# A change to a kernel

A Trainium2 kernel in Tile. Each change is traced through the code before it is run; then its result is given, and at the end why.

## The inputs

From the reference program:

~~~python
kernel_name = 'mk_recurrent_d1_jaxref_r4_cfdb0b'
_drawn_inputs = setup_inputs
def setup_inputs(seed: int=0):
    np.random.seed(seed)
    _w = jnp.asarray
    def _L0_attn_setup():
        import jax, jax.numpy as jnp
        import numpy as np
        B, T, D, H = (4, 512, 256, 16)
        HD = D // H
        def l2_norm(x, eps=1e-12):
            return x / jnp.maximum(jnp.linalg.norm(x, axis=-1, keepdims=True), eps)
        key = jax.random.key(seed)
        ks = jax.random.split(key, 11)
        std = 0.02
        w = lambda k, shape: jax.random.normal(k, shape, jnp.float32) * std
        return dict(x=jax.random.normal(ks[0], (B, T, D), jnp.float32), Wq=w(ks[1], (D, D)), Wk=w(ks[2], (D, D)), Wv=w(ks[3], (D, D)), Wgamma=w(ks[4], (D, H)), Wf1=w(ks[5], (D, HD)), Wf2=w(ks[6], (HD, D)), Wog1=w(ks[7], (D, HD)), Wog2=w(ks[8], (HD, D)), norm_w=jnp.ones((D,), jnp.float32), Wo=w(ks[9], (D, D)))
    _L0_attn_in = _L0_attn_setup()
    def _L0_ffn_setup():
        import jax, jax.numpy as jnp
        import numpy as np
        B, S, D = (2, 512, 256)
        E, K, DFF = (8, 2, 4 * 256)
        EPS_GATE = 1e-08
        EPS_LN = 1e-05
        key = jax.random.key(seed)
        ks = jax.random.split(key, 4)
        scaled = lambda k, shape, fan: jax.random.normal(k, shape, jnp.float32) / np.sqrt(fan).astype(np.float32)
        return {'x': jax.random.normal(ks[0], (B, S, D), jnp.float32), 'Wg': scaled(ks[1], (D, E), D), 'bg': jnp.zeros((E,), jnp.float32), 'W1': scaled(ks[2], (E, D, DFF), D), 'b1': jnp.zeros((E, DFF), jnp.float32), 'W2': scaled(ks[3], (E, DFF, D), DFF), 'b2': jnp.zeros((E, D), jnp.float32), 'gamma': jnp.ones((D,), jnp.float32), 'beta': jnp.zeros((D,), jnp.float32)}
    _L0_ffn_in = _L0_ffn_setup()
    _d = {'L0_attn_x': _L0_attn_in['x'], 'L0_attn_Wq': _L0_attn_in['Wq'], 'L0_attn_Wk': _L0_attn_in['Wk'], 'L0_attn_Wv': _L0_attn_in['Wv'], 'L0_attn_Wgamma': _L0_attn_in['Wgamma'], 'L0_attn_Wf1': _L0_attn_in['Wf1'], 'L0_attn_Wf2': _L0_attn_in['Wf2'], 'L0_attn_Wog1': _L0_attn_in['Wog1'], 'L0_attn_Wog2': _L0_attn_in['Wog2'], 'L0_attn_norm_w': _L0_attn_in['norm_w'], 'L0_attn_Wo': _L0_attn_in['Wo'], 'L0_ffn_Wg': _L0_ffn_in['Wg'], 'L0_ffn_bg': _L0_ffn_in['bg'], 'L0_ffn_W1': _L0_ffn_in['W1'], 'L0_ffn_b1': _L0_ffn_in['b1'], 'L0_ffn_W2': _L0_ffn_in['W2'], 'L0_ffn_b2': _L0_ffn_in['b2'], 'L0_ffn_gamma': _L0_ffn_in['gamma'], 'L0_ffn_beta': _L0_ffn_in['beta']}
    _x0 = _d['L0_attn_x']
    _d['L0_attn_x'] = jax.random.normal(jax.random.fold_in(jax.random.key(seed), 1), (8, 512, 256), dtype=_x0.dtype)
    del _x0
    return _d
def setup_inputs(seed=0):
    import zlib
    import numpy as np
    out = dict(_drawn_inputs(seed))
    spreads = {'L0_attn_norm_w': (1.0, 0.2),
     'L0_ffn_bg': (0.0, 0.1),
     'L0_ffn_b1': (0.0, 0.365),
     'L0_ffn_b2': (0.0, 0.1),
     'L0_ffn_gamma': (1.0, 0.2),
     'L0_ffn_beta': (0.0, 0.404)}
    factors = {'L0_attn_Wgamma': 8.0,
     'L0_attn_Wf1': 8.0,
     'L0_attn_Wf2': 8.0,
     'L0_attn_Wog1': 8.0,
     'L0_attn_Wog2': 8.0}
    for name, (base, spread) in spreads.items():
        noise = np.random.default_rng([zlib.crc32(name.encode()), seed]).standard_normal(out[name].shape)
        drawn = base * np.exp(spread * noise) if base else spread * noise
        out[name] = jnp.asarray(drawn.astype(out[name].dtype))
    for name, factor in factors.items():
        out[name] = (out[name] * factor).astype(out[name].dtype)
    return out
~~~

## The kernel

This version passes the check below. Parts that the changes do not touch are left out, as marked.

~~~python
from contextlib import ExitStack
from itertools import zip_longest
import concourse.bass as bass
import concourse.tile as tile
from concourse import mybir
from concourse.masks import make_identity
from concourse._compat import with_exitstack
F32 = mybir.dt.float32
I32 = mybir.dt.int32
AF = mybir.ActivationFunctionType
ALU = mybir.AluOpType
AX = mybir.AxisListType
PSUM = bass.MemoryType.PSUM
DRAM = bass.MemoryType.DRAM
P = 128
NB = 64
# ... lines 17 to 22 stand in the diff
def recurrent_attn_moe_kernel(
    ctx: ExitStack,
    tc: tile.TileContext,
    x: bass.AP,
    Wq: bass.AP,
    Wk: bass.AP,
    Wv: bass.AP,
    Wgamma: bass.AP,
    Wf1: bass.AP,
# ... lines 32 to 45 left out
):
    nc = tc.nc
    B, T, D = x.shape
    H = Wgamma.shape[1]
    HD = D // H
    E, _, DFF = W1.shape
    KD = D // P
    NF = DFF // P
    NTB = T // NB
    NP = B * NB // P
    NT = NTB * NP
    HP = P // HD
    SB = HB * HD
    NSB = P // SB
    NX = 2 * NT * P // TS + E - 1
    assert B * H == P and KD == 2 and 2 * NB == P and B * NB == 512 and NP == 4
    assert len(CS) == NTB and NSB <= 4 and 2 * SB <= P
    const = ctx.enter_context(tc.tile_pool(name="const", bufs=1))
    dram = ctx.enter_context(tc.tile_pool(name="dram", bufs=1, space=DRAM))
    ps_c = ctx.enter_context(tc.tile_pool(name="ps_c", bufs=1, space=PSUM))
    ps_p = ctx.enter_context(tc.tile_pool(name="ps_p", bufs=4, space=PSUM))
    def bank(name):
        return ps_p.tile([P, 512], F32, tag="ps", name=name)
    ident = const.tile([P, P], F32, name="ident")
# ... lines 70 to 72 left out
    ones = const.tile([P, P], F32, name="ones")
    nc.gpsimd.memset(ones, 1.0)
    upper = const.tile([P, P], F32, name="upper")
    nc.gpsimd.affine_select(
        upper, ones, pattern=[[1, P]], base=0, channel_multiplier=-1,
# ... lines 78 to 86 left out
    xs_dram = dram.tile([NX * TS, D], F32, name="xs_dram")
    y_dram = dram.tile([NX * TS, D], F32, name="y_dram")
    kqd_d, g_d, og_d, v_d, fq_d, pc_d, kt_d, ro_d, o_d = ([] for _ in range(9))
    for s, C in enumerate(CS):
        for to, shape, name in (
            (kqd_d, [3, P, HD, NB], "kqd"),
            (g_d, [P, NB], "g"),
            (og_d, [HD, B * NB], "og"),
            (v_d, [B // 2, NB, 2, D], "v"),
# ... lines 96 to 109 stand in the diff
    gam_sb = const.tile([P, D], F32, name="gam_sb")
    bet_sb = const.tile([P, D], F32, name="bet_sb")
    bg_sb = const.tile([P, E], F32, name="bg_sb")
    sp = ctx.enter_context(tc.tile_pool(name="inner", bufs=2))
    PC = ps_c.tile([P, 4, 4, P], F32, name="PC")
    nc.vector.memset(PC, 0.0)
    def rows_of(ap, s, bb):
        return ap.rearrange("(c bb) t d -> bb t c d", bb=2)[bb, s * NB : (s + 1) * NB]
    prologue = ctx.enter_context(ExitStack())
    tokens = prologue.enter_context(tc.tile_pool(name="tokens", bufs=1, side="right"))
    xn = tokens.tile([P, NT, D], F32, name="xn")
    b1T = tokens.tile([P, E * NF], F32, name="b1T")
    projecting = ExitStack()
    setup = projecting.enter_context(tc.tile_pool(name="setup", bufs=2, side="right"))
    def load_weight(name, w, n):
        t = setup.tile([P, KD, n], F32, name=name, bufs=1)
# ... lines 126 to 133 stand in the diff
        xt = xn[:, s * NP : (s + 1) * NP]
        mv = setup.tile([P, NP, 2], F32, name="mv")
        for n in range(NP):
            st = setup.tile([P, 6], F32, name="st", bufs=4)
            nc.vector.bn_stats(st, xt[:, n])
            nc.vector.bn_aggr(mv[:, n], st)
        rstd = setup.tile([P, NP], F32, name="rstd")
        nc.scalar.activation(rstd, mv[:, :, 1], AF.Sqrt, bias=eps)
        nc.vector.reciprocal(rstd, rstd)
        for n in range(NP):
            nc.vector.tensor_scalar(
                xt[:, n], xt[:, n], mv[:, n, 0:1], rstd[:, n : n + 1],
                ALU.subtract, ALU.mult,
# ... lines 147 to 153 stand in the diff
        )
    wf2_sb = setup.tile([HD, D], F32, name="wf2_sb", bufs=1)
# ... lines 156 to 166 stand in the diff
    zero = const.tile([P, D], F32, name="zero")
    nc.gpsimd.memset(zero, 0.0)
    pg = bank("pg")
    def transposed(s):
        xT = setup.tile([P, KD, B * NB], F32, name="xT")
        for j in range(KD):
            pt = bank("pt")
            for n in range(NP):
                nc.tensor.transpose(
                    pt[:, n * P : (n + 1) * P], xn[:, s * NP + n, j * P : (j + 1) * P], ident
                )
            nc.scalar.copy(xT[:, j], pt)
        return xT
    def logits(s, xT):
        for n in range(NP):
            for j in range(KD):
                nc.tensor.matmul(
                    pg[:, (s * NP + n) * E : (s * NP + n + 1) * E],
                    xT[:, j, n * P : (n + 1) * P],
                    wg_sb[:, j],
                    start=(j == 0),
                    stop=(j == KD - 1),
                )
    def project(s, xT):
# ... lines 191 to 229 left out
        for n in range(0, NP, 2):
            pv = bank("pv")
            for k in range(2):
                for j in range(KD):
                    nc.tensor.matmul(
# ... lines 235 to 238 left out
                        stop=(j == KD - 1),
# ... lines 240 to 242 left out
            for bb in range(2):
                nc.scalar.dma_start(
                    v_d[s][n : n + 2, :, bb].rearrange("c t d -> t c d"),
                    st[bb * NB : (bb + 1) * NB].rearrange("p (c d) -> p c d", c=2),
                )
# ... lines 248 to 261 stand in the diff
        step = 1
        while step < NT:
            t = gp.tile(shape, F32, tag="sums", name="sums", bufs=2)
            nc.vector.tensor_copy(t[:, :step], sums[-1][:, :step])
            nc.vector.tensor_tensor(
                t[:, step:], sums[-1][:, step:], sums[-1][:, : NT - step], ALU.add
            )
            sums.append(t)
            step *= 2
        upto = sums[-1]
        before = gp.tile(shape, F32, name="before")
        nc.vector.tensor_tensor(before, upto, both, ALU.subtract)
        pr = ps_p.tile([P, 512], F32, tag="ps", name="pr")
# ... lines 275 to 296 left out
        base = gp.tile([P, E], F32, name="base")
# ... lines 298 to 306 left out
        for i, hot in enumerate((hot1, hot2)):
            at = gp.tile(shape, F32, tag="sums", name="at", bufs=2)
# ... lines 309 to 324 left out
        NFREE = free.shape[1]
        nth = gp.tile([P, NFREE], I32, name="nth")
        nc.gpsimd.iota(nth, [[P, NFREE]], base=0, channel_multiplier=1)
        nthf = gp.tile([P, NFREE], F32, name="nthf")
        nc.vector.tensor_copy(nthf, nth)
        shape = [P, NFREE, E]
# ... lines 331 to 345 left out
        nc.gpsimd.iota(first, [[TS, NX]], base=0, channel_multiplier=0)
        firstf = gp.tile([P, NX], F32, name="firstf")
        nc.vector.tensor_copy(firstf, first)
        tiles = [P, NX, E]
        past = gp.tile(tiles, F32, name="past")
        nc.vector.tensor_tensor(
            past,
            firstf.unsqueeze(2).to_broadcast(tiles),
            end.unsqueeze(1).to_broadcast(tiles),
            ALU.is_ge,
        )
        which = gp.tile([P, NX], F32, name="which")
# ... lines 358 to 363 stand in the diff
        nc.vector.tensor_copy(numberf, number)
        nc.vector.tensor_tensor(
            past,
            which.unsqueeze(2).to_broadcast(tiles),
            numberf.unsqueeze(1).to_broadcast(tiles),
            ALU.is_equal,
        )
        pick = [P, NX, NF, E]
# ... lines 372 to 379 left out
    def gate(gp, pg):
        if True:
            shape = [P, NT, E]
            def wide(t):
# ... lines 384 to 431 left out
        for to, what in moves:
# ... lines 433 to 440 left out
    def op(size):
        return 0.08 + size / 960
    def fetch(s):
        raw = sp.tile([P, 3, HD, NB], F32, tag="raw", name="raw", bufs=1)
        nc.sync.dma_start(
            raw.rearrange("p n k t -> p n (k t)"), kqd_d[s].rearrange("n p k t -> p n (k t)")
        )
        g = sp.tile([P, NB], F32, name="g")
        nc.sync.dma_start(g, g_d[s])
        made[s] = raw, g
    def turn_keys(s):
        raw, g = made[s]
        X = sp.tile([P, 3, NB, HD], F32, name="X", bufs=1)
        for m in (0, 2, 1):
            nc.scalar.copy(X[:, m], raw[:, m].rearrange("p k t -> p t k"))
        sq = scratch([NB, HD], "scratch_q", NB * HD)
        nc.scalar.activation(sq, X[:, 0], AF.Square)
        made[s] = X, g, sq
    def scratch(shape, tag, room):
        t = sp.tile([P, room], F32, tag=tag, name=tag, bufs=1)
        size = 1
        for m in shape:
            size *= m
        axes = "abcd"[: len(shape)]
        return t[:, :size].rearrange(
            f"p ({' '.join(axes)}) -> p {' '.join(axes)}", **dict(zip(axes, shape))
        )
    def paired(one, other):
        for a, b in zip_longest(one, other, fillvalue=None):
            cost = 0.0
            for f in (a, b):
                if f is not None:
                    f()
                    cost += f.cost
            yield cost
    class Do:
        def __init__(self, cost, f, *args):
            self.cost, self.f, self.args = cost, f, args
        def __call__(self):
            self.f(*self.args)
    def fine(s):
        C = CS[s]
        n = NB // C
        W = C + HD
# ... lines 485 to 495 left out
        Z = sp.tile([P, n, C, W], F32, name="Z", bufs=3)
# ... lines 497 to 502 left out
        fq = sp.tile([P, HD, n, 2, C], F32, tag="raw", name="fq", bufs=1)
        A = sp.tile([P, n, C, C], F32, name="A", bufs=1)
        FA = sp.tile([P, 2 * B, n, 2 * C], F32, name="FA")
        PcF = sp.tile([P, 2 * B, n], F32, name="PcF")
        pcs = sp.tile([P, HD, n], F32, name="pcs")
        step = X.rearrange("p n (c i) k -> p n i c k", i=C)
        def product(m, i, upto, tag):
            pr = scratch([n, upto, HD], tag, NB * HD)
# ... lines 511 to 518 left out
        def reduce_one():
            if sums:
                to, pr = sums.pop(0)
                nc.vector.tensor_reduce(to, pr, AX.X, ALU.add)
        for i in range(C):
            if i:
                nc.vector.tensor_tensor(
# ... lines 526 to 528 left out
                    ALU.mult,
                )
                reduce_one()
                nc.vector.tensor_tensor(dec[:, :, i], dec[:, :, i - 1], dc[:, :, i], ALU.mult)
                pr = product(0, i, i, "scratch_a")
                reduce_one()
                sums.append((A[:, :, i, :i], pr))
            pr = product(1, i, i + 1, "scratch_q")
# ... lines 537 to 543 stand in the diff
            nc.vector.tensor_tensor(
                aq, X[:, m], dec.rearrange("p c i k -> p (c i) k"), ALU.mult
            )
            reduce_one()
            nc.scalar.copy(
                fq[:, :, :, m].rearrange("p k c i -> p c i k"),
# ... lines 550 to 569 stand in the diff
            nc.vector.tensor_tensor(
                pr,
                Z[:, :, l, l:].unsqueeze(2).to_broadcast([P, n, l, w]),
                A[:, :, l, :l].unsqueeze(3).to_broadcast([P, n, l, w]),
                ALU.mult,
# ... lines 575 to 588 stand in the diff
            yield Do(cost, product, l, w)
            yield Do(cost, add, l)
    def fine_cost(s):
        C = CS[s]
        n = NB // C
        return (
            8 * op(NB * HD)
            + C * op(n * HD)
# ... lines 597 to 632 stand in the diff
    def by_state(s, c):
        C = CS[s]
        FA, PcF = made[s][:2]
        S = now["S"]
        for m in range(4):
            for q in range(4):
                for b in range(NSB):
                    lo = b * SB
# ... lines 641 to 657 left out
    def store_chunks():
        for store in pending:
            store()
        pending.clear()
    def last(s, c):
        return s == NTB - 1 and c == NB // CS[s] - 1
    def add_v(s, c):
        C = CS[s]
        if c % 2 == 0:
            now["RO"] = cp[0].tile([P, 2, 2 * D], F32, name="RO")
        RO = now["RO"]
        ro = RO[:, c % 2]
        shape = "p (m b v) -> p m b v"
# ... lines 671 to 698 stand in the diff
                    )
    def renew():
        S = cp[0].tile([P, 4, 4, SB], F32, name="S")
        for h in range(HB):
            at = slice(h * HD, (h + 1) * HD)
            nc.vector.scalar_tensor_tensor(
                S.rearrange(flat)[:, :, at],
                p4.rearrange(flat)[:, :, at],
# ... lines 707 to 711 left out
        now["S"] = S
    def parts(s):
        n = NB // CS[s]
        if s < NTB - 2:
            return [(0, n)]
        if s == NTB - 2:
            return [(0, n // 2), (n // 2, n)]
        return [(0, n // 2), (n // 2, n * 3 // 4), (n * 3 // 4, n)]
# ... lines 720 to 765 stand in the diff
            w1 = mp.tile([P, KD, DFF], F32, name="w1")
# ... lines 767 to 775 stand in the diff
                xs, xs_dram[t * TS : (t + 1) * TS].rearrange("(n p) d -> p n d", p=P)
            )
            return xs
        def turn(xs):
            pt = bank("pt").rearrange("p (j t) -> p j t", j=KD)
            for j in range(KD):
                for n in range(TS // P):
                    nc.tensor.transpose(
                        pt[:, j, n * P : (n + 1) * P], xs[:, n, j * P : (j + 1) * P], ident
                    )
            xT = mp.tile([P, KD, TS], F32, name="xT_s")
# ... lines 787 to 797 stand in the diff
            hs = []
            for f in range(0, NF, 2):
                ph = bank("ph").rearrange("p (k t) -> p k t", k=2)
                h = mp.tile([P, 2, TS], F32, name="h", bufs=6)
                hs.append(h)
                for k in range(2):
                    for j in range(KD):
                        nc.tensor.matmul(
                            ph[:, k],
                            w1[:, j, (f + k) * P : (f + k + 1) * P],
                            xT[:, j],
                            start=(j == 0),
                            stop=(j == KD - 1),
                        )
                for k in range(2):
                    nc.scalar.activation(
# ... lines 814 to 821 stand in the diff
            if t + 1 < NX:
                xT = turn(xs)
# ... lines 824 to 830 stand in the diff
                        hs[f // 2][:, f % 2, n * P : (n + 1) * P],
                        w2[:, f],
                        start=False,
                        stop=(f == NF - 1),
# ... lines 835 to 859 stand in the diff
        nc.vector.bn_aggr(mv[:, i], st)
    def deviation(fp, mv):
        r = fp.tile([P, 2, NP], F32, name="r", bufs=4)
        nc.scalar.activation(r[:, 0], mv[:, :, 1], AF.Sqrt, bias=eps)
        yield 0.5
        nc.vector.reciprocal(r[:, 0], r[:, 0])
        nc.vector.scalar_tensor_tensor(r[:, 1], mv[:, :, 0], -1.0, r[:, 0], ALU.mult, ALU.mult)
        return r
    def normed(t, i, r):
# ... lines 869 to 900 stand in the diff
            for k in range(2):
# ... lines 902 to 926 stand in the diff
                nc.vector.tensor_tensor(o[:, i : i + 2], o[:, i : i + 2], sgs[i // 2], ALU.mult)
# ... lines 928 to 944 stand in the diff
        for i in range(0, NP, 2):
            po = bank("po").rearrange("p (n d) -> p n d", n=2)
            for k in range(2):
                for j in range(KD):
                    nc.tensor.matmul(
                        po[:, k], zTs[i // 2][:, k, j], wo_sb[:, j],
                        start=(j == 0), stop=(j == KD - 1),
                    )
            nc.vector.tensor_tensor(g[:, i : i + 2], po, g[:, i : i + 2], ALU.mult)
# ... lines 954 to 964 stand in the diff
    nw_sb = setup.tile([P, KD], F32, name="nw_sb", bufs=1)
    for j in range(KD):
        nc.sync.dma_start(nw_sb[:, j : j + 1], norm_w[j * P : (j + 1) * P].unsqueeze(1))
    for j in range(KD):
        nc.vector.tensor_scalar_mul(wo_sb[:, j], wo_sb[:, j], nw_sb[:, j : j + 1])
    WAIT = "nothing to do yet"
    class Work:
        def __init__(self, lanes):
            self.lanes = lanes
            self.queue = []
            self.credit = 0.0
            self.turn = 0
        def spend(self, share):
            self.credit += share
            waiting = 0
            while self.queue and self.credit > 0 and waiting < self.lanes:
                self.turn = (self.turn + 1) % min(self.lanes, len(self.queue))
                cost = next(self.queue[self.turn], None)
                if cost is None:
                    self.queue.pop(self.turn)
                elif cost is WAIT:
                    waiting += 1
                else:
                    self.credit -= cost
                    waiting = 0
            if not self.queue or waiting:
                self.credit = 0.0
    def both(share, other):
        for _ in range(8):
            inner.spend(share / 8)
            beside.spend(other / 8)
    late = ExitStack()
    def everything_else():
        for s in range(1, NTB):
            xT = transposed(s)
            yield 1.0
            yield from project(s, xT)
        projecting.close()
        prologue.close()
        with tc.tile_pool(name="moe", bufs=2, side="right") as mp:
            yield from experts(mp)
# ... lines 1006 to 1062 stand in the diff
                if not last(s, c):
# ... lines 1064 to 1089 stand in the diff
    late.close()
_INS = [
    'L0_attn_x', 'L0_attn_Wq', 'L0_attn_Wk', 'L0_attn_Wv', 'L0_attn_Wgamma', 'L0_attn_Wf1',
    'L0_attn_Wf2', 'L0_attn_Wog1', 'L0_attn_Wog2', 'L0_attn_norm_w', 'L0_attn_Wo', 'L0_ffn_Wg',
# ... lines 1094 to 1096 left out
def kernel(**inputs):
# ... lines 1098 to 1104 left out
    for name in _INS:
        a = _np.ascontiguousarray(inputs[name])
        arrays[f"in_{name}_dram"] = a
        args.append(nc.dram_tensor(f"in_{name}_dram", a.shape, _mybir.dt.from_np(a.dtype), kind="ExternalInput").ap())
    for i, (shape, dtype) in enumerate(_OUTS):
        dt = _mybir.dt.from_np(_np.dtype(dtype))
        args.append(nc.dram_tensor(f"out_{i}_dram", shape, dt, kind="ExternalOutput").ap())
# ... lines 1112 to 1116 left out
~~~

## The check

Each version is built for the chip and then run in the instruction-level simulator with its race detector on. The run must end, and the outputs must be finite and agree with the reference within bounds. A version can fail by a data race, a semaphore race, a deadlock, NaN or inf, wrong values, a read of memory that it has not written, or a refusal by the build. The simulator fills memory that was never written with NaN and refuses most reads of bytes that still belong to an earlier tile. Tile gives a tile its slot at its first write; tiles of one tag take their slots in the order in which the code first writes them, while other ready work may be reordered; a deadlock over slots is found when the kernel is built.

## Change 1, to the kernel above

~~~diff
--- before.py
+++ after.py
@@ -17,6 +17,7 @@
 CS = [16, 16, 16, 16, 16, 16, 16, 16]
 HB = 4
 EARLY = 50.0
+LEAD = 10.0
 PART = 0.85
 TS = 256
 @with_exitstack
@@ -96,14 +97,16 @@
             (fq_d, [P, HD, 2 * NB], "fq"),
             (pc_d, [P, HD, NB // C], "pc"),
             (kt_d, [NB, P, HD], "kt"),
-            (ro_d, [B // 2, NB // C, 2 * C, 2 * D], "ro"),
-            (o_d, [P, NB, HD], "o"),
+            (ro_d, [B // 2, 2 * C, NB // C, 2 * D], "ro"),
+            (o_d, [NB, B, D], "o"),
         ):
             to.append(dram.tile(shape, F32, name=f"{name}_{s}"))
     share = const.tile([P, 2, NT], F32, name="share")
     slot = const.tile([P, 2, NT], I32, name="slot")
     free = const.tile([P, NX * TS // P - 2 * NT], I32, name="free")
     owner = const.tile([P, NX], I32, name="owner")
+    owned = const.tile([P, NX], F32, name="owned")
+    b2_sb = const.tile([E, D], F32, name="b2_sb")
     bias = const.tile([P, NX, NF], F32, name="bias")
     wo_sb = const.tile([P, KD, D], F32, name="wo_sb")
     wog2_sb = const.tile([HD, D], F32, name="wog2_sb")
@@ -126,8 +129,8 @@
         nc.sync.dma_start(t, w.rearrange("(j p) n -> p j n", p=P))
         return t
     def load_tokens(s):
-        for bb in range(2):
-            nc.sync.dma_start(
+        for bb, queue in enumerate((nc.sync, nc.scalar)):
+            queue.dma_start(
                 xn[bb * NB : (bb + 1) * NB, s * NP : (s + 1) * NP], rows_of(x, s, bb)
             )
     def norm(s):
@@ -147,7 +150,9 @@
             )
     wfg_sb = setup.tile([P, KD, 64 + HD], F32, name="wfg_sb", bufs=1)
     nc.gpsimd.memset(wfg_sb, 0.0)
-    load_tokens(0)
+    wg_sb = load_weight("wg_sb", Wg, E)
+    for s in range(NTB):
+        load_tokens(s)
     for lo, w in ((0, Wf1), (32, Wgamma), (64, Wog1)):
         nc.sync.dma_start(
             wfg_sb[:, :, lo : lo + HD], w.rearrange("(j p) n -> p j n", p=P)
@@ -156,11 +161,7 @@
     nc.sync.dma_start(wf2_sb, Wf2)
     wk_sb = load_weight("wk_sb", Wk, D)
     wq_sb = load_weight("wq_sb", Wq, D)
-    wg_sb = load_weight("wg_sb", Wg, E)
-    load_tokens(1)
     wv_sb = load_weight("wv_sb", Wv, D)
-    for s in range(2, NTB):
-        load_tokens(s)
     nc.sync.dma_start(bg_sb, bg.partition_broadcast(P))
     b1r = setup.tile([E * NF, P], F32, name="b1r", bufs=1)
     nc.sync.dma_start(b1r, b1.rearrange("e (f p) -> (e f) p", p=P))
@@ -248,14 +249,12 @@
             yield 1.8
     for s in range(NTB):
         norm(s)
-        xT = transposed(s)
-        logits(s, xT)
-        if s == 0:
-            for _ in project(s, xT):
-                pass
-            pb = bank("pb")
-            nc.tensor.transpose(pb[:, : E * NF], b1r, ident[: E * NF, : E * NF])
-            nc.vector.tensor_copy(b1T, pb[:, : E * NF])
+        logits(s, transposed(s))
+    for _ in project(0, transposed(0)):
+        pass
+    pb = bank("pb")
+    nc.tensor.transpose(pb[:, : E * NF], b1r, ident[: E * NF, : E * NF])
+    nc.vector.tensor_copy(b1T, pb[:, : E * NF])
     def route(gp, wide, hot1, hot2, both):
         shape = [P, NT, E]
         sums = [both]
@@ -358,6 +357,11 @@
         nc.vector.tensor_reduce(which, past, AX.X, ALU.add)
         nc.vector.tensor_scalar_min(which, which, float(E - 1))
         nc.vector.tensor_copy(owner, which)
+        lane = gp.tile([P, 1], I32, name="lane")
+        nc.gpsimd.iota(lane, [[1, 1]], base=0, channel_multiplier=1)
+        lanef = gp.tile([P, 1], F32, name="lanef")
+        nc.vector.tensor_copy(lanef, lane)
+        nc.vector.tensor_scalar(owned, which, lanef, None, ALU.is_equal)
         number = gp.tile([P, E], I32, name="number")
         nc.gpsimd.iota(number, [[1, E]], base=0, channel_multiplier=0)
         numberf = gp.tile([P, E], F32, name="numberf")
@@ -537,7 +541,6 @@
             sums.append((Z[:, :, : i + 1, i], pr))
             yield op(n * HD) + 5 * op(n * (i + 1) * HD)
         nc.vector.tensor_copy(pcs.rearrange("p k c -> p c k"), dec[:, :, C - 1])
-        nc.sync.dma_start(pc_d[s], pcs)
         reduce_one()
         for m, tag in ((0, "scratch_a"), (1, "scratch_o")):
             aq = scratch([NB, HD], tag, NB * HD)
@@ -550,20 +553,29 @@
                 aq.rearrange("p (c i) k -> p c i k", i=C),
             )
             yield 1.5 * op(NB * HD)
-        nc.sync.dma_start(fq_d[s], fq.rearrange("p k c a i -> p k (c a i)"))
-        nc.sync.dma_start(
-            FA.rearrange("p g c i -> p g (c i)"),
-            fq_d[s].rearrange("(g h) k x -> (h k) g x", h=HP),
-        )
-        nc.sync.dma_start(PcF, pc_d[s].rearrange("(g h) k c -> (h k) g c", h=HP))
-        if s + 1 < NTB:
-            fetch(s + 1)
-        made[s] = FA, PcF, Z, A
+        made[s] = FA, PcF, Z, A, fq, pcs
+    def hand_over(s, l):
+        C = CS[s]
+        if l == C - 2:
+            _, _, _, _, fq, pcs = made[s]
+            nc.sync.dma_start(fq_d[s], fq.rearrange("p k c a i -> p k (c a i)"))
+            nc.sync.dma_start(pc_d[s], pcs)
+        if l == C * 3 // 4:
+            FA, PcF = made[s][:2]
+            nc.sync.dma_start(
+                FA.rearrange("p g c i -> p g (c i)"),
+                fq_d[s].rearrange("(g h) k x -> (h k) g x", h=HP),
+            )
+            nc.sync.dma_start(PcF, pc_d[s].rearrange("(g h) k c -> (h k) g c", h=HP))
+            if s + 1 < NTB:
+                fetch(s + 1)
+        if l == C * 3 // 8 and s + 1 < NTB:
+            turn_keys(s + 1)
     def solve(s, lo, hi, tag):
         C = CS[s]
         n = hi - lo
         W = C + HD
-        Z, A = (t[:, lo:hi] for t in made[s][2:])
+        Z, A = (t[:, lo:hi] for t in made[s][2:4])
         kept = {}
         def product(l, w):
             pr = kept[l] = scratch([n, l, w], tag, NB * HD)
@@ -575,14 +587,14 @@
             )
         def add(l):
             nc.vector.tensor_tensor(Z[:, :, :l, l:], Z[:, :, :l, l:], kept.pop(l), ALU.add)
-            if l == C // 2 and lo == 0 and s + 1 < NTB:
-                turn_keys(s + 1)
+            if lo == 0:
+                hand_over(s, l)
             if l == 1 and hi == NB // C:
                 nc.sync.dma_start(
                     kt_d[s].rearrange("t p k -> p t k"),
                     made[s][2].rearrange("p c j w -> p (c j) w")[:, :, C:],
                 )
-                load_chunks(s, 0)
+                solved.append(s)
         for l in range(C - 1, 0, -1):
             w = W - l
             cost = op(n * l * w)
@@ -597,36 +609,41 @@
             + sum(5 * op(n * (i + 1) * HD) for i in range(C))
             + sum(2 * op(n * l * (C + HD - l)) for l in range(1, C))
         )
-    made = {}
+    made, solved = {}, []
     GC = 2
     vz, cp, pending = [], [], []
     now = {}
+    groups = [(s, c) for s, C in enumerate(CS) for c in range(0, NB // C, GC)]
     def open_chain(pool):
         cp.append(pool)
-        now["loads"] = 0
         for i in range(2):
             t = pool.tile([P, GC, 2 * D], F32, name=f"vz{i}", bufs=1)
-            nc.gpsimd.memset(t, 0.0)
+            nc.vector.memset(t, 0.0)
             vz.append(t)
+        for s, c in groups[:2]:
+            load_values(s, c)
     def begin_chain():
         S = cp[0].tile([P, 4, 4, SB], F32, name="S")
         nc.vector.memset(S, 0.0)
         now["S"] = S
-    def load_chunks(s, c):
+    def load_values(s, c):
         C = CS[s]
-        VZ = vz[now["loads"] % 2]
-        now["loads"] += 1
-        KT = cp[0].tile([P, GC, 2 * D], F32, name="KT")
+        VZ = vz[groups.index((s, c)) % 2]
         for q in range(4):
-            lo, at = 32 * q, slice(c * C, (c + GC) * C)
             nc.sync.dma_start(
-                VZ[lo : lo + C], v_d[s][q, at].rearrange("(c i) b d -> i c (b d)", i=C)
-            )
+                VZ[32 * q : 32 * q + C],
+                v_d[s][q, c * C : (c + GC) * C].rearrange("(c i) b d -> i c (b d)", i=C),
+            )
+        now["values", s, c] = VZ
+    def load_keys(s, c):
+        C = CS[s]
+        KT = cp[0].tile([P, 2 * D], F32, name="KT", bufs=3)
+        for q in range(4):
             nc.sync.dma_start(
-                KT[lo : lo + C],
-                kt_d[s][at, 32 * q : 32 * q + 32].rearrange("(c i) p k -> i c (p k)", i=C),
-            )
-        now[s, c // GC] = VZ, KT
+                KT[32 * q : 32 * q + C],
+                kt_d[s][c * C : (c + 1) * C, 32 * q : 32 * q + 32].rearrange("i p k -> i (p k)"),
+            )
+        now["keys", s, c] = KT
     p1 = PC[:, :NSB, :, P // 2 : P // 2 + SB]
     p4 = PC[:, :, :, :SB]
     flat = "p q m v -> p (q m) v"
@@ -671,28 +688,36 @@
         nc.vector.tensor_tensor(
             ro.rearrange(shape, m=4, v=SB),
             p1.rearrange("p b m v -> p m b v"),
-            now[s, c // GC][0][:, c % GC].rearrange(shape, m=4, v=SB),
+            now["values", s, c // GC * GC][:, c % GC].rearrange(shape, m=4, v=SB),
             ALU.add,
         )
         now["ro"] = ro
         def store():
+            if 2 * C == 32:
+                nc.gpsimd.dma_start(
+                    ro_d[s].rearrange("q r c d -> (q r) c d")[:, c - 1 : c + 1], RO
+                )
+                return
             for q in range(4):
-                nc.sync.dma_start(
-                    ro_d[s][q, c - 1 : c + 1].rearrange("c r d -> r c d"),
-                    RO[32 * q : 32 * q + 2 * C],
+                nc.gpsimd.dma_start(
+                    ro_d[s][q, :, c - 1 : c + 1], RO[32 * q : 32 * q + 2 * C]
                 )
         if c % 2 == 1:
             pending.append(store)
+        if c % GC == GC - 1:
+            at = groups.index((s, c - GC + 1)) + 2
+            if at < len(groups):
+                load_values(*groups[at])
     def by_keys(s, c):
         C = CS[s]
-        KT, ro = now[s, c // GC][1], now["ro"]
+        KT, ro = now["keys", s, c], now["ro"]
         for m in range(4):
             for q in range(4):
                 for b in range(NSB):
                     lo = m * P + b * SB
                     nc.tensor.matmul(
                         p4[b * SB : (b + 1) * SB, q, m],
-                        KT[32 * q : 32 * q + C, c % GC, lo : lo + SB],
+                        KT[32 * q : 32 * q + C, lo : lo + SB],
                         ro[32 * q : 32 * q + C, lo : lo + SB],
                         start=True,
                         stop=True,
@@ -720,46 +745,58 @@
     def load_output(s, lo, hi):
         C = CS[s]
         if lo == 0:
-            now["out", s] = cp[0].tile([P, NB // C, 2 * C, HD], F32, name="ro")
-        ro = now["out", s][:, lo:hi]
+            now["R", s] = cp[0].tile([P, C, NB // C, HD], F32, name="R")
+        R = now["R", s]
         for q in range(4):
-            nc.sync.dma_start(
-                ro[32 * q : 32 * q + 32].rearrange("p c r v -> p (c r) v"),
-                ro_d[s][q, lo:hi].rearrange("c r (p v) -> p (c r) v", v=HD),
-            )
+            src = ro_d[s][q, :C].rearrange("r c (p v) -> p r c v", v=HD)
+            dst = R[32 * q : 32 * q + 32]
+            if hi - lo == NB // C:
+                src, dst = (t.rearrange("p r c v -> p (r c) v") for t in (src, dst))
+                nc.sync.dma_start(dst, src)
+                continue
+            for c in range(lo, hi):
+                nc.sync.dma_start(dst[:, :, c], src[:, :, c])
+        loaded.append((s, lo))
     def output(s, lo, hi, tag):
         C = CS[s]
         n = hi - lo
         Z = made[s][2][:, lo:hi]
-        ro = now["out", s][:, lo:hi]
+        R = now["R", s][:, :, lo:hi]
+        if lo == 0:
+            now["O", s] = cp[0].tile([P, NB // C, C, HD], F32, name="O")
+        O = now["O", s][:, lo:hi]
         kept = {}
         def product(j):
             shape = [P, n, C - j, HD]
-            pr = kept[j] = scratch([n, C - j, HD], tag, NB * HD)
+            pr = kept[j] = scratch([n, C - j, HD], tag, NB * HD) if j else O
             nc.vector.tensor_tensor(
                 pr,
                 Z[:, :, j, j:C].unsqueeze(3).to_broadcast(shape),
-                ro[:, :, j].unsqueeze(2).to_broadcast(shape),
+                R[:, j].unsqueeze(2).to_broadcast(shape),
                 ALU.mult,
             )
         def add(j):
-            o = ro[:, :, C + j :]
+            o = O[:, :, j:]
             nc.vector.tensor_tensor(o, o, kept.pop(j), ALU.add)
-            if j == C - 1:
-                nc.sync.dma_start(
-                    o_d[s].rearrange("p (c i) v -> p c (i v)", i=C)[:, lo:hi],
-                    ro[:, :, C:].rearrange("p c i v -> p c (i v)"),
-                )
-                if hi == NB // C:
-                    written.append(s)
+        def store():
+            at = slice(lo * C, hi * C)
+            nc.sync.dma_start(
+                o_d[s][at].rearrange("t b (h v) -> (b h) t v", v=HD),
+                O.rearrange("p c i v -> p (c i) v"),
+            )
+            if hi == NB // C:
+                written.append(s)
         for j in range(C):
             cost = op(n * (C - j) * HD)
             yield Do(cost, product, j)
-            yield Do(cost, add, j)
+            if j:
+                yield Do(cost, add, j)
+        yield Do(0.0, store)
     def output_cost(s):
         C = CS[s]
-        return sum(2 * op(NB // C * i * HD) for i in range(1, C + 1))
-    written = []
+        return sum(2 * op(NB // C * i * HD) for i in range(1, C)) + op(NB * HD)
+    written, loaded, done = [], [], []
+    begun, turned = [0], [0]
     def experts(mp):
         def load_weights(t):
             e = nc.sync.value_load(owner[0:1, t : t + 1], min_val=0, max_val=E - 1)
@@ -767,9 +804,7 @@
             nc.sync.dma_start(w1, W1[bass.ds(e, 1)].rearrange("o (j p) f -> p (o j) f", p=P))
             w2 = mp.tile([P, NF, D], F32, name="w2")
             nc.sync.dma_start(w2, W2[bass.ds(e, 1)].rearrange("o (f p) d -> p (o f) d", p=P))
-            b2e = mp.tile([1, D], F32, name="b2e")
-            nc.sync.dma_start(b2e, b2[bass.ds(e, 1)])
-            return w1, w2, b2e
+            return w1, w2
         def load_rows(t):
             xs = mp.tile([P, TS // P, D], F32, name="xs")
             nc.sync.dma_start(
@@ -787,11 +822,11 @@
             nc.scalar.copy(xT, pt)
             return xT
         def store(t, y):
-            nc.sync.dma_start(
+            nc.gpsimd.dma_start(
                 y_dram[t * TS : (t + 1) * TS].rearrange("(n p) d -> p n d", p=P), y
             )
-        xs, nxt, y = load_rows(0), load_rows(1), None
-        w1, w2, b2e = load_weights(0)
+        xs, nxt = load_rows(0), load_rows(1)
+        w1, w2 = load_weights(0)
         xT = turn(xs)
         yield 0.9
         for t in range(NX):
@@ -814,8 +849,6 @@
                         h[:, k], ph[:, k], AF.Gelu, bias=bias[:, t, f + k : f + k + 1]
                     )
                 if f == 0:
-                    if y is not None:
-                        store(t - 1, y)
                     xs, nxt = nxt, load_rows(t + 2) if t + 2 < NX else None
                     ahead = load_weights(t + 1) if t + 1 < NX else None
                 yield 1.9
@@ -824,7 +857,13 @@
                 yield 0.9
             py = bank("py").rearrange("p (n d) -> p n d", d=D)
             for n in range(TS // P):
-                nc.tensor.matmul(py[:, n], ones[0:1], b2e, start=True, stop=False)
+                nc.tensor.matmul(
+                    py[:, n],
+                    owned[:E, t : t + 1].to_broadcast([E, P]),
+                    b2_sb,
+                    start=True,
+                    stop=False,
+                )
                 for f in range(NF):
                     nc.tensor.matmul(
                         py[:, n],
@@ -835,25 +874,26 @@
                     )
                 if n == 0:
                     yield 3.9
-            y = mp.tile([P, TS // P, D], F32, name="y", bufs=1)
+            y = mp.tile([P, TS // P, D], F32, name="y")
             nc.scalar.copy(y, py)
+            store(t, y)
             if ahead:
-                w1, w2, b2e = ahead
+                w1, w2 = ahead
             yield 3.9
-        store(NX - 1, y)
     experts_cost = NX * (4 * 1.9 + 0.9 + 2 * 3.9)
     def gather(fp, s):
-        ys = fp.tile([P, NP, 2, D], F32, name="ys")
+        g = fp.tile([P, NP, D], F32, name="g", bufs=5)
+        y = fp.tile([P, NP, D], F32, name="y2")
         for i in range(NP):
             n = s * NP + i
-            for k in range(2):
-                ins = nc.gpsimd.indirect_dma_start(
-                    out=ys[:, i, k],
+            for k, to in enumerate((g, y)):
+                nc.gpsimd.indirect_dma_start(
+                    out=to[:, i],
                     out_offset=None,
                     in_=y_dram[:, :],
                     in_offset=bass.IndirectOffsetOnAxis(ap=slot[:, k, n : n + 1], axis=0),
                 )
-        return ys
+        return g, y
     def moments(fp, t, i, mv):
         st = fp.tile([P, 6], F32, name="st_f", bufs=4)
         nc.vector.bn_stats(st, t)
@@ -869,32 +909,46 @@
         nc.scalar.activation(
             t, t, AF.Identity, bias=r[:, 1, i : i + 1], scale=r[:, 0, i : i + 1]
         )
-    def finish(fp, s, ahead):
-        xt = fp.tile([P, NP, D], F32, name="xt_f")
-        for bb in range(2):
-            nc.sync.dma_start(xt[bb * NB : (bb + 1) * NB], rows_of(x, s, bb))
-        og1 = fp.tile([HD, B * NB], F32, name="og1")
-        nc.sync.dma_start(og1, og_d[s])
-        ys = ahead.pop(s)
-        yield 0.5
-        g = fp.tile([P, NP, D], F32, name="g")
-        mv = fp.tile([P, NP, 2], F32, name="mv_g")
+    def combine(fp, s, ahead, gates):
+        while s not in ahead:
+            yield WAIT
+        g, y = ahead.pop(s)
+        mv = fp.tile([P, NP, 2], F32, name="mv_g", bufs=3)
         for i in range(NP):
             n = s * NP + i
-            nc.scalar.activation(g[:, i], ys[:, i, 0], AF.Identity, scale=share[:, 0, n : n + 1])
+            nc.scalar.activation(g[:, i], g[:, i], AF.Identity, scale=share[:, 0, n : n + 1])
         yield 1.0
         for i in range(NP):
             n = s * NP + i
             nc.vector.scalar_tensor_tensor(
-                g[:, i], ys[:, i, 1], share[:, 1, n : n + 1], g[:, i], ALU.mult, ALU.add
-            )
-            moments(fp, g[:, i], i, mv)
-            yield 1.1
+                g[:, i], y[:, i], share[:, 1, n : n + 1], g[:, i], ALU.mult, ALU.add
+            )
+        yield 1.9
+        while s - 3 >= len(done):
+            yield WAIT
         if s + 2 < NTB:
             ahead[s + 2] = gather(fp, s + 2)
+        for i in range(NP):
+            moments(fp, g[:, i], i, mv)
+        yield 2.5
         r = yield from deviation(fp, mv)
         for i in range(NP):
             normed(g[:, i], i, r)
+        yield 1.0
+        wide = [P, NP, D]
+        nc.vector.tensor_tensor(g, g, gam_sb.unsqueeze(1).to_broadcast(wide), ALU.mult)
+        yield 1.2
+        nc.vector.tensor_tensor(g, g, bet_sb.unsqueeze(1).to_broadcast(wide), ALU.add)
+        nc.scalar.activation(g, g, AF.Silu)
+        gates[s] = g
+        yield 1.2
+    def finish(fp, s, gates):
+        while begun[0] > turned[0]:
+            yield WAIT
+        begun[0] += 1
+        og1 = fp.tile([HD, B * NB], F32, name="og1", bufs=1)
+        nc.sync.dma_start(og1, og_d[s])
+        yield 0.5
         sgs = []
         for i in range(0, NP, 2):
             p2 = bank("p2").rearrange("p (n d) -> p n d", n=2)
@@ -902,25 +956,24 @@
                 nc.tensor.matmul(
                     p2[:, k], og1[:, (i + k) * P : (i + k + 1) * P], wog2_sb, start=True, stop=True
                 )
-            sg = fp.tile([P, 2, D], F32, tag="half", name="sg", bufs=3)
+            sg = fp.tile([P, 2, D], F32, name="sg")
             nc.scalar.activation(sg, p2, AF.Sigmoid)
             sgs.append(sg)
         yield 1.5
-        wide = [P, NP, D]
-        nc.vector.tensor_tensor(g, g, gam_sb.unsqueeze(1).to_broadcast(wide), ALU.mult)
-        nc.vector.tensor_tensor(g, g, bet_sb.unsqueeze(1).to_broadcast(wide), ALU.add)
-        nc.scalar.activation(g, g, AF.Silu)
-        yield 2.5
         while s not in written:
             yield WAIT
-        o = fp.tile([P, NP, H, HD], F32, name="o_f")
-        for b in range(B):
-            lo = (b % 2) * NB
-            nc.sync.dma_start(
-                o[lo : lo + NB, b // 2], o_d[s][b * H : (b + 1) * H].rearrange("h t v -> t h v")
-            )
-        o = o.rearrange("p n h v -> p n (h v)")
+        o = fp.tile([P, NP, D], F32, name="o_f")
+        t = fp.tile([P, NP, D], F32, name="by_state", bufs=1)
+        for bb in range(2):
+            at = slice(bb * NB, (bb + 1) * NB)
+            for q in range(4):
+                nc.sync.dma_start(
+                    t[at, q],
+                    ro_d[s][q, CS[s] :, :, bb * D : (bb + 1) * D].rearrange("i c d -> c i d"),
+                )
+            nc.sync.dma_start(o[at], o_d[s].rearrange("t (c bb) d -> bb t c d", bb=2)[bb])
         yield 2.0
+        nc.vector.tensor_tensor(o, o, t, ALU.add)
         mv = fp.tile([P, NP, 2], F32, name="mv_f")
         for i in range(NP):
             if i % 2 == 0:
@@ -928,17 +981,24 @@
             moments(fp, o[:, i], i, mv)
             if i % 2:
                 yield 1.9
+        turned[0] += 1
+        xt = fp.tile([P, NP, D], F32, name="xt_f")
+        for bb in range(2):
+            nc.sync.dma_start(xt[bb * NB : (bb + 1) * NB], rows_of(x, s, bb))
         r = yield from deviation(fp, mv)
         for i in range(NP):
             normed(o[:, i], i, r)
         yield 1.5
+        while s not in gates or len(done) < s:
+            yield WAIT
+        g = gates[s]
         zTs = []
         for i in range(0, NP, 2):
             pz = bank("pz").rearrange("p (n j t) -> p n j t", n=2, j=KD)
             for k in range(2):
                 for j in range(KD):
                     nc.tensor.transpose(pz[:, k, j], o[:, i + k, j * P : (j + 1) * P], ident)
-            zT = fp.tile([P, 2, KD, P], F32, tag="half", name="zT", bufs=3)
+            zT = fp.tile([P, 2, KD, P], F32, name="zT")
             nc.scalar.copy(zT, pz)
             zTs.append(zT)
         yield 2.0
@@ -954,11 +1014,13 @@
         yield 2.0
         nc.vector.tensor_tensor(xt, xt, g, ALU.add)
         for bb in range(2):
-            nc.sync.dma_start(rows_of(out, s, bb), xt[bb * NB : (bb + 1) * NB])
+            nc.gpsimd.dma_start(rows_of(out, s, bb), xt[bb * NB : (bb + 1) * NB])
+        done.append(s)
     with tc.tile_pool(name="gate", bufs=1) as gp:
         gate(gp, pg)
     scatter()
     nc.sync.dma_start(wog2_sb, Wog2)
+    nc.sync.dma_start(b2_sb, b2)
     nc.sync.dma_start(gam_sb, gamma.partition_broadcast(P))
     nc.sync.dma_start(bet_sb, beta.partition_broadcast(P))
     nc.sync.dma_start(wo_sb, Wo.rearrange("(j p) n -> p j n", p=P))
@@ -1006,57 +1068,75 @@
         fp = late.enter_context(tc.tile_pool(name="fin", bufs=2, side="right"))
         ahead = {s: gather(fp, s) for s in range(2)}
         yield 1.0
+        gates = {}
+        beside.queue.append(combine(fp, 0, ahead, gates))
         for s in range(NTB):
-            beside.queue.append(finish(fp, s, ahead))
-    inner, beside = Work(1), Work(2)
+            if s + 1 < NTB:
+                beside.queue.append(combine(fp, s + 1, ahead, gates))
+            beside.queue.append(finish(fp, s, gates))
+    inner, beside = Work(1), Work(4)
     beside.queue.append(everything_else())
+    def with_output(s):
+        n = NB // CS[s]
+        if s < 2:
+            return paired(
+                solve(s, 0, n // 2, "scratch_a"), solve(s, n // 2, n, "scratch_o")
+            )
+        return paired(
+            solve(s, 0, n, "scratch_a"), output(s - 2, 0, NB // CS[s - 2], "scratch_o")
+        )
+    def recurrence():
+        for s in range(NTB):
+            yield from fine(s)
+            while s > 1 and (s - 2, 0) not in loaded:
+                yield WAIT
+            yield from with_output(s)
+        s, n = NTB - 2, NB // CS[NTB - 2]
+        while (s, 0) not in loaded:
+            yield WAIT
+        yield from paired(
+            output(s, 0, n // 2, "scratch_a"), output(s, n // 2, n, "scratch_o")
+        )
+        s, n = NTB - 1, NB // CS[NTB - 1]
+        while (s, 0) not in loaded:
+            yield WAIT
+        yield from paired(output(s, 0, n // 2, "scratch_a"), ())
+        while (s, n // 2) not in loaded:
+            yield WAIT
+        yield from paired(
+            output(s, n // 2, n * 3 // 4, "scratch_a"), output(s, n * 3 // 4, n, "scratch_o")
+        )
     with tc.manual_schedule():
         fetch(0)
         turn_keys(0)
-        n = NB // CS[0]
-        def halves(s):
-            n = NB // CS[s]
-            return paired(
-                solve(s, 0, n // 2, "scratch_a"), solve(s, n // 2, n, "scratch_o")
-            )
-        inner.queue += [fine(0), halves(0)]
+        inner.queue.append(recurrence())
         open_chain(ctx.enter_context(tc.tile_pool(name="chain", bufs=2)))
         cost = fine_cost(0)
         for _ in range(4):
             both(cost / 4, EARLY / 4)
-        while inner.queue:
+        while 0 not in solved:
             inner.spend(1.0)
         begin_chain()
+        inner.spend(LEAD)
+        for c in range(2):
+            load_keys(0, c)
         per_chunk = (7 * 15.3 + experts_cost - EARLY) / (PART * sum(NB // C for C in CS))
         for s, C in enumerate(CS):
             n = NB // C
-            cost = output_cost(s - 1) if s else 0.0
-            if s + 1 < NTB:
-                inner.queue.append(fine(s + 1))
-                cost += fine_cost(s + 1)
-                if s:
-                    inner.queue.append(
-                        paired(
-                            solve(s + 1, 0, NB // CS[s + 1], "scratch_a"),
-                            *(output(s - 1, lo, hi, "scratch_o") for lo, hi in parts(s - 1)),
-                        )
-                    )
-                else:
-                    inner.queue.append(halves(1))
-            else:
-                inner.queue.append(
-                    paired(
-                        *(
-                            output(s - 1, lo, hi, tag)
-                            for (lo, hi), tag in zip(parts(s - 1), ("scratch_a", "scratch_o"))
-                        )
-                    )
-                )
+            while s not in solved:
+                inner.spend(1.0)
+            cost = fine_cost(s + 1) if s + 1 < NTB else 0.0
+            if s:
+                cost += output_cost(s - 1)
             cost /= n
             for c in range(n):
+                if s and c == 0:
+                    load_keys(s, 0)
+                if c + 1 < n:
+                    load_keys(s, c + 1)
                 by_state(s, c)
-                if c % GC == 1 and c + GC - 1 < n:
-                    load_chunks(s, c + GC - 1)
+                if s == NTB - 1 and c == 0:
+                    load_output(s - 1, 0, NB // CS[s - 1])
                 inner.spend(0.3 * cost)
                 add_v(s, c)
                 both(0.25 * cost, 0.5 * per_chunk)
@@ -1064,26 +1144,14 @@
                     by_keys(s, c)
                     inner.spend(0.25 * cost)
                     renew()
-                if c == n - 1:
-                    store_chunks()
-                    for lo, hi in parts(s):
-                        if s < NTB - 1 or lo:
-                            load_output(s, lo, hi)
-                both(0.2 * cost, 0.5 * per_chunk)
-                if s == NTB - 1 and c == n // 2 - 1:
-                    store_chunks()
-                    load_output(s, *parts(s)[0])
-                    inner.queue.append(paired(output(s, *parts(s)[0], "scratch_q"), ()))
-            while inner.queue:
-                inner.spend(1.0)
-        inner.queue.append(
-            paired(
-                *(
-                    output(s, lo, hi, tag)
-                    for (lo, hi), tag in zip(parts(s)[1:], ("scratch_a", "scratch_o"))
-                )
-            )
-        )
+                both(0.1 * cost, 0.25 * per_chunk)
+                if c == 1 and s and s < NTB - 1:
+                    load_output(s - 1, 0, NB // CS[s - 1])
+                if s == NTB - 1 and c == n // 2:
+                    load_output(s, 0, n // 2)
+                both(0.1 * cost, 0.25 * per_chunk)
+        store_chunks()
+        load_output(NTB - 1, n // 2, n)
         while inner.queue or beside.queue:
             inner.spend(3.0)
             beside.spend(3.0)
~~~

### Trace

1. The diff in order.
   - Constants and DRAM: `LEAD`; `ro_d` becomes [4, 32, 4, 512] and `o_d` [64, 8, 256]; new `owned` and `b2_sb`.
   - Setup: all token loads move early, over two queues; all norms and logits come before `project(0)`.
   - Routing: `owned` by `is_equal`.
   - `fine`/`solve`: the `fq`, `pcs`, `FA`, `PcF` and `fetch` DMAs move into `hand_over`.
   - Chain: `load_chunks` splits into `load_values` (`vz`) and `load_keys` (`KT`, three slots); RO stores go to gpsimd.
   - Output: `R` and `O` tiles; the state rows are now added in `finish`.
   - Experts: b2 enters through a K=8 matmul; `y` gets two slots.
   - Finish: `combine` and `finish` are separate generators over four lanes.
   - Main: one `recurrence` generator with WAITs.

2. Setup. `wg_sb` is loaded before the loop of `logits`. `pg` holds one of four `ps` banks and each `pt` takes another, so three rotate. Each logit group opens and closes on its own E columns before the next opens, which suits the bank-wide clearing that the Trainium skill's PSUM page describes. `project(0, transposed(0))` reads `xn` after `norm(0)`. This closes.

3. Bias of the experts. `owned[e, t]` is 1 where `which[e, t] == e`. `which` comes from clamped whole floats. It also feeds `past` on every partition for `bias`, so it is the same on all partitions. The matmul takes lhsT [8,128] at step 0 and rhs `b2_sb` [8,256], giving the row b2[owner] on all 128 outputs with `start=True`. `nc.sync.dma_start(b2_sb, b2)` precedes the experts. Values agree.

4. `hand_over` with C=16 fires at l=14, 12 and 6, only for `lo == 0`. At 14 `fq` and `pcs` are stored; at 12 `FA` and `PcF` are read back, then `fetch(s + 1)` writes `raw`, which shares one slot with `fq`. `fq`'s last reader, the store, was issued at 14, so the slot wait points backwards. At 6 `turn_keys` reads `raw`; X(s) was last used in `fine(s)`. Does `made[s]` still hold six items then? `turn_keys(s + 1)` sets only `made[s + 1]`, and `made[s][2:4]` gives Z and A.

5. `FA` has two slots. Could FA(s) be written while `by_state(s-2)` is still to be issued? `recurrence` waits at stage s for `(s - 2, 0)` in `loaded`. That is set in main s−1 at c=1, when all of main s−2 has been issued. Stage 1 uses the free slot. Z: output(s) runs in stage s+2, and Z(s+3) comes after it, so three slots suffice.

6. Values. The groups are (0,0), (0,2), (1,0) and so on, 16 in all, with buffer index mod 2. `add_v` at (0,1) reads `vz0`, then loads (1,0) into it; `by_keys` reads `ro` instead of VZ. Is `v_d[1]` written by then? Four `both` calls spend EARLY=50 on `everything_else`; a slice costs about 15.3, so three slices are issued. Later, NX=39 gives about 25.5 per chunk, well ahead of one slice per four chunks. The last `at` is past `len(groups)` and is skipped. Rows 16..31 of each quadrant stay zero from the memset.

7. Keys. Before the loop (0,0) and (0,1) are loaded; at s=0, c=0, `load_keys(s, c + 1)` loads (0,1) again. That is a third slot with the same bytes, and the earlier copy has no reader. Then (0,2) finds a free slot: the earlier (0,1) copy has no reader, and the `by_keys` of (0,0) was issued before. For s≥1, `while s not in solved` guarantees that the `kt_d[s]` store precedes. Rows read, `32q : 32q+16`, are those written.

8. RO stores. The explicit `store_chunks()` at c=n−1 is gone; the only printed call is after the loop. Are stores of s−1 issued before `load_output(s - 1)`? Both earlier calls of that load (c=1, and c=0 for the last s) stand after `by_state`, and the half load of s=7 stands at c=2, after `by_state` of c=2. These places fit a call inside the unprinted lines of `by_state` (641 to 657), where old chunks would also have been flushed. The deciding line is left out. With it, pairs (0,1) go out at c=2 and (2,3) at the next c=0, all before their loads. No printed line shows a failure here.

9. Store layout: 2C=32, so `(q r)` is 128 rows, stride 2048 throughout; RO is [128,2,512]. Equal shapes.

10. Output. `R` is [128,16,4,16]; `R[:, j]` gives [P,n,16], broadcast to [P,n,16−j,16]. j=0 writes all of `O`; j=1..15 add to `O[:, :, j:]`. The old code added onto the state rows; now `finish` adds `by_state`, read from rows `CS[s] :` of `ro_d`. O's partition (b h) matches `o_d`'s `(b h) t v`. R's two slots: R(7), loaded in main 7 at c=2, replaces R(5). output(5) is paired with solve(7); product(15) falls in the same pair step (30) as solve's `add(1)`, which appends to `solved`, so R(5)'s last read is already issued.

11. Shapes of the `by_state` load: `t[at, q]` is [64,256], while `"i c d -> c i d"` gives [4,16,256] with c of stride 512 and i of stride 2048. The element order agrees with token c·16+i, but the ranks differ and the source cannot be merged. Other printed DMAs match their shapes. Whether `dma_start` balances this is not shown; the Trainium skill does not say. It stays an open risk of a build refusal.

12. Finish slots. `by_state`, `og1` (one slot) and `sg` (two) are used only between `begun` and `turned`, so one finish holds them. `zT` is guarded by `len(done) < s`. `g` has five slots: gather(s+2) needs `done` ≥ s−2, so slices s−2..s+2 are live. `y2` has two; each gather follows its own y's last read, so at most two are live, even if combine(1) gathers before combine(0). `o_f` has two; a third finish starts only after the second has turned, several turns after the first could transpose. A lane pop can skip one entry of the queue, yet the head depends only on earlier entries, on `written`, or on a later finish that has begun and itself waits only for `written` until it has turned.

13. Loop ends. Main s=2 needs stage 2, whose load came in main 1; stage 7 needs load 5, from main 6; the final stages need (6,0), (7,0) and (7,2), all issued. No WAIT lacks its append.

14. Space: fin is about 58 KiB against moe's 56; chain loses 2 KiB of KT and const gains little more than 1. The total cannot be formed.

15. Forecast. No certain fault is found. The riskiest access is `load_output` against the deferred RO stores; it rests on an unprinted flush that all three load positions fit. The second risk is the unequal-rank load. Passing is the more likely result.

Verdict before the run: it passes the check (chance of passing: 73 in 100).

### Result

The version passed the check.

## Why change 1 passed

A near version deadlocked:

~~~text
DeadlockException: Deadlock detected!
Tile zT_10315 (needed by I-10316, InstTensorCopy from kernel.py::997) is waiting for a slot of tag 'half' of pool 'fin' (bufs=3); all of that tag's slots are held by sg_10272, sg_10303, sg_10308.
Tile xt_f_10391 (needed by I-10392, InstDMACopy from kernel.py::982) is waiting for a slot of tag 'xt_f' (without tag= or offset=, a tile's tag is its name) of pool 'fin' (bufs=2); all of that tag's slots are held by xt_f_10199, xt_f_10379.
If the tiles on a line above must be live at the same time, raise bufs= for their tag or give some of them another tag.
  line 1175, in kernel: with _tile.TileContext(nc) as tc:
~~~

From that version to this one:

~~~diff
--- before.py
+++ after.py
@@ -797,4 +797,5 @@
         return sum(2 * op(NB // C * i * HD) for i in range(1, C)) + op(NB * HD)
     written, loaded, done = [], [], []
+    begun, turned = [0], [0]
     def experts(mp):
         def load_weights(t):
@@ -943,4 +944,7 @@
         yield 1.2
     def finish(fp, s, gates):
+        while begun[0] > turned[0]:
+            yield WAIT
+        begun[0] += 1
         og1 = fp.tile([HD, B * NB], F32, name="og1", bufs=1)
         nc.sync.dma_start(og1, og_d[s])
@@ -953,5 +957,5 @@
                     p2[:, k], og1[:, (i + k) * P : (i + k + 1) * P], wog2_sb, start=True, stop=True
                 )
-            sg = fp.tile([P, 2, D], F32, tag="half", name="sg", bufs=3)
+            sg = fp.tile([P, 2, D], F32, name="sg")
             nc.scalar.activation(sg, p2, AF.Sigmoid)
             sgs.append(sg)
@@ -978,4 +982,5 @@
             if i % 2:
                 yield 1.9
+        turned[0] += 1
         xt = fp.tile([P, NP, D], F32, name="xt_f")
         for bb in range(2):
@@ -985,5 +990,5 @@
             normed(o[:, i], i, r)
         yield 1.5
-        while s not in gates:
+        while s not in gates or len(done) < s:
             yield WAIT
         g = gates[s]
@@ -994,5 +999,5 @@
                 for j in range(KD):
                     nc.tensor.transpose(pz[:, k, j], o[:, i + k, j * P : (j + 1) * P], ident)
-            zT = fp.tile([P, 2, KD, P], F32, tag="half", name="zT", bufs=3)
+            zT = fp.tile([P, 2, KD, P], F32, name="zT")
             nc.scalar.copy(zT, pz)
             zTs.append(zT)
~~~

The easiest break is slot use when several `finish` generators interleave over `Work(4)`.

In the near version `sg` and `zT` shared `tag="half"` with `bufs=3`. The message shows all three slots held by `sg_10272`, `sg_10303` and `sg_10308` while `zT_10315` waits. `xt_f_10391` waits behind `xt_f_10199` and `xt_f_10379`. Two `sg` tiles of one `finish` cannot fill three slots, so at least two slices had begun. An `sg` is freed only by its later multiply into `o`. That multiply likely stood on VectorE behind the stuck slice's `po` by `g` multiply, which needs `zT`; the message does not name this pair.

Here `while begun[0] > turned[0]` lets one slice at a time create and use `sg`; `turned[0] += 1` comes after both multiplies. `sg` and `zT` have their own tags, two slots each. `len(done) < s` makes the `zT` and output tail run in slice order, so an older `xt_f` is freed by work already issued or next in turn. Which of these lines alone would suffice was not run.

The deciding rule comes from the message: a tile waits while all slots of its tag are held. In-order VectorE is the Trainium skill's statement in its TensorE page.

On a chip. No chip run of this version is shown, and a pass in the simulator leaves that open.

The trace in hindsight. Step 12 decided it: "holds them" follows from `begun` and `turned`, and "`zT` is guarded by `len(done) < s`" names the other guard. It did not discuss the third `xt_f`, though the same guards order it. The pass settles step 11's doubt: the builder took the [4,16,256] source for the [64,256] destination. It also supports step 8's reliance on a flush in the left-out `by_state` lines, which was an inference. Step 14 left the space total unformed, and the build accepted it. The second risk named, in step 11, stands in the passing version and is harmless to the check.

To carry over. When generators for several slices are interleaved by hand, count for each tag how many slices can hold a slot at once, and find the guard that lets the release of a slice that holds a slot be issued before another slice's blocked work on the same engine.
